# A change to a kernel

A Trainium2 kernel in Tile. Each change is traced through the code before it is run; then its result is given, and at the end why.

## The inputs

From the reference program:

~~~python
kernel_name = 'mk_xattn_seq_d4_seqx_r4_88f8f2'
~~~

The reference program's inputs, by name, type and shape:

~~~text
x: float32 [32, 128, 1024]
ctx_4096: float32 [32, 128, 1024]
mask_Bx1x4096_ff1: float32 [32, 1, 1024]
L0_xattn_W_in: float32 [384, 128]
L0_xattn_b_in: float32 [384]
L0_xattn_W_out: float32 [128, 128]
L0_xattn_b_out: float32 [128]
L1_xattn_Wq: float32 [1024, 1024]
L1_xattn_Aq: float32 [1024, 16]
L1_xattn_Bq: float32 [16, 1024]
L1_xattn_Wk: float32 [1024, 256]
L1_xattn_Ak: float32 [1024, 16]
L1_xattn_Bk: float32 [16, 256]
L1_xattn_Wv: float32 [1024, 256]
L1_xattn_Av: float32 [1024, 16]
L1_xattn_Bv: float32 [16, 256]
L1_xattn_Wo: float32 [1024, 1024]
L1_xattn_Ao: float32 [1024, 16]
L1_xattn_Bo: float32 [16, 1024]
L2_xattn_W_in: float32 [384, 128]
L2_xattn_b_in: float32 [384]
L2_xattn_W_out: float32 [128, 128]
L2_xattn_b_out: float32 [128]
L3_xattn_W1: float32 [6, 6]
L3_xattn_g1: float32 [6]
L3_xattn_b1: float32 [6]
L3_xattn_W2: float32 [3, 6]
L3_xattn_g2: float32 [3]
L3_xattn_b2: float32 [3]
L3_xattn_W3: float32 [1, 3]
L3_xattn_g3: float32 [1]
L3_xattn_b3: float32 [1]
~~~

## The kernel

This version passes the check below.

~~~python
import math
from contextlib import ExitStack
import concourse.bass as bass
import concourse.tile as tile
from concourse import mybir
from concourse.masks import make_identity
from concourse._compat import with_exitstack
F32 = mybir.dt.float32
U32 = mybir.dt.uint32
BF16 = mybir.dt.bfloat16
AF = mybir.ActivationFunctionType
ALU = mybir.AluOpType
AX = mybir.AxisListType
PSUM = bass.MemoryType.PSUM
DRAM = bass.MemoryType.DRAM
P = 128
B, C, T = 32, 128, 1024
NT = T // P
NH0, CH = 8, 64
DH0 = C // NH0
NCH = T // CH
NEG = -1000000000.0
EPS = 1e-05
NH1, NKV, HD = 32, 8, 32
KV = NKV * HD
R = 16
LORA = 2.0
KN = 30
KR = 32
TINY = 1e-20
LOWEST = -3.4028234663852886e38
CT = 2 * NT
NCK = B * NT // CT
CW = CT * KN
HALF_PI = math.pi / 2.0
def bcast(ap, axis, n):
    v = ap.unsqueeze(axis)
    shape = list(v.shape)
    shape[axis] = n
    return v.to_broadcast(shape)
@with_exitstack
def stacked_xattn_kernel(ctx: ExitStack, tc: tile.TileContext, io: dict, out: bass.AP):
    nc = tc.nc
    V, S, PE = nc.vector, nc.scalar, nc.tensor
    const = ctx.enter_context(tc.tile_pool(name="const", bufs=1))
    dram1 = ctx.enter_context(tc.tile_pool(name="dram1", bufs=1, space=DRAM))
    ident = const.tile([P, P], F32, name="ident")
    make_identity(nc, ident)
    mean_ones = const.tile([P, P], F32, name="mean_ones")
    V.memset(mean_ones, 1.0 / P)
    eps_t = const.tile([P, 1], F32, name="eps_t")
    V.memset(eps_t, EPS)
    NG = P // 4
    hl_d = dram1.tile([P, B, 2, NT * NG], BF16, name="hl_d")
    hi_d = dram1.tile([B * NT, KR, P], BF16, name="hi_d")
    quad = const.tile([P, 1], F32, name="quad")
    for q in range(4):
        V.memset(quad[32 * q : 32 * q + 32, :], 8.0 * q)
    att_d = dram1.tile([P, B * NT * KR], F32, name="att_d")
    x3_d = dram1.tile([P, B * NT * C], F32, name="x3_d")
    with ExitStack() as st:
        l3 = st.enter_context(tc.tile_pool(name="l3", bufs=1))
        kw = st.enter_context(tc.tile_pool(name="kw", bufs=2))
        kv_ = st.enter_context(tc.tile_pool(name="kv", bufs=3))
        w1p = st.enter_context(tc.tile_pool(name="w1p", bufs=1))
        pd_ps = st.enter_context(tc.tile_pool(name="pd_ps", bufs=2, space=PSUM))
        sm_ps = st.enter_context(tc.tile_pool(name="sm_ps", bufs=1, space=PSUM))
        g_ps = st.enter_context(tc.tile_pool(name="g_ps", bufs=1, space=PSUM))
        neg_one = l3.tile([P, 1], F32, name="neg_one")
        V.memset(neg_one, -1.0)
        neg_half = l3.tile([P, P], F32, name="neg_half")
        V.memset(neg_half, -0.5)
        co = l3.tile([P, B * NT * KN, 3], F32, name="co")
        cent = l3.tile([P, B * NT, 3], F32, name="cent")
        nc.sync.dma_start(cent, io["pts"].rearrange("(t p) i -> p t i", p=P))
        def small(name, n):
            t = l3.tile([P, n], F32, name=name)
            nc.sync.dma_start(t, io[name].partition_broadcast(P))
            return t
        W1, g1, b1 = small("W1", 36), small("g1", 6), small("b1", 6)
        W2, g2, b2 = small("W2", 18), small("g2", 3), small("b2", 3)
        W3, g3, b3 = small("W3", 3), small("g3", 1), small("b3", 1)
        u1 = l3.tile([P, 6, 3], F32, name="u1")
        ub = l3.tile([P, 6], F32, name="ub")
        W1v = W1.rearrange("p (j i) -> p j i", i=6)
        V.tensor_reduce(ub, W1v[:, :, 3:6], AX.X, ALU.add)
        V.tensor_scalar(ub, ub, 1.0 / 3.0, None, ALU.mult)
        V.tensor_tensor(u1, W1v[:, :, 0:3], W1v[:, :, 3:6], ALU.add)
        V.tensor_tensor(u1, u1, bcast(ub, 2, 3), ALU.subtract)
        ctab = l3.tile([P, 3, B, 3, NT], BF16, name="ctab")
        rest = l3.tile([P, B, 3, NT], F32, name="rest")
        V.tensor_copy(rest, cent.rearrange("p (b l) i -> p b i l", l=NT))
        for i in range(3):
            V.tensor_copy(ctab[:, i], rest)
            if i < 2:
                V.tensor_tensor(rest, rest, ctab[:, i], ALU.subtract)
        iota_p = l3.tile([P, 1], F32, name="iota_p")
        nc.gpsimd.iota(iota_p, pattern=[[0, 1]], base=0, channel_multiplier=1,
                       allow_small_or_imprecise_dtypes=True)
        iota_l = l3.tile([P, NT], F32, name="iota_l")
        nc.gpsimd.iota(iota_l, pattern=[[1, NT]], base=0, channel_multiplier=0,
                       allow_small_or_imprecise_dtypes=True)
        st1 = l3.tile([P, 6, NCK, 6], F32, name="st1")
        st2 = l3.tile([P, 3, NCK, 6], F32, name="st2")
        st3 = l3.tile([P, 1, NCK, 6], F32, name="st3")
        def work(tag):
            return w1p.tile([P, CW], F32, name=tag, tag=tag, bufs=2 if tag in "hqtw" else 1)
        def knn(b):
            p = kw.tile([P, T], F32, name="p")
            nc.sync.dma_start(p, io["ctx"][b])
            sq = kw.tile([P, T], F32, name="sq")
            S.activation(sq, p, AF.Square)
            xx_ps = sm_ps.tile([P, NT], F32, name="xx_ps")
            for t in range(NT):
                PE.matmul(xx_ps[:, t : t + 1], sq[:, t * P : t * P + P], neg_one, start=True, stop=True)
            idx = kw.tile([P, NT, KR], U32, name="idx")
            nxx = kw.tile([P, NT], F32, name="nxx")
            S.copy(nxx, xx_ps)
            for t in range(NT):
                pd = pd_ps.tile([P, T], F32, name="pd")
                for h in range(2):
                    s = slice(512 * h, 512 * h + 512)
                    PE.matmul(pd[:, s], p[:, t * P : t * P + P], p[:, s], start=True, stop=False)
                    PE.matmul(pd[:, s], neg_half, sq[:, s], start=False, stop=True)
                v = kv_.tile([P, T], F32, name="v")
                S.activation(v, pd, AF.Identity, bias=nxx[:, t : t + 1], scale=2.0)
                top = kv_.tile([P, 8], F32, name="top")
                for r in range(KR // 8):
                    ix = idx[:, t, 8 * r : 8 * r + 8]
                    V.max(top, v)
                    V.max_index(ix, top, v)
                    if r < KR // 8 - 1:
                        V.match_replace(v, top, v, LOWEST)
            n = slice(b * NT, (b + 1) * NT)
            ixt = kw.tile([P, NT, NG], U32, name="ixt")
            V.transpose(ixt.rearrange("p t g -> p (t g)"), idx.rearrange("p t k -> p (t k)"))
            u = kw.tile([P, NT, NG], U32, name="u")
            V.tensor_scalar(u, ixt, P - 1, None, ALU.bitwise_and)
            hl = kw.tile([P, 2, NT, NG], BF16, name="hl")
            V.tensor_copy(hl[:, 0], u)
            for q in range(4):
                h = slice(q * NG, q * NG + NG)
                nc.sync.dma_start(hi_d[n, :, h].rearrange("t k g -> k t g"), hl[h, 0])
            V.tensor_scalar(u, ixt, 7, None, ALU.logical_shift_right)
            V.tensor_scalar(hl[:, 1], u, quad, None, ALU.add)
            nc.sync.dma_start(hl_d[:, b], hl.rearrange("p e t g -> p e (t g)"))
            V.tensor_scalar(idx, idx, 7, None, ALU.logical_shift_right)
            lof = kw.tile([P, NT * KR], BF16, name="lof")
            V.tensor_copy(lof, idx.rearrange("p t k -> p (t k)"))
            el = kw.tile([P, NT * KR, NT], BF16, name="el", bufs=1)
            V.tensor_tensor(el, bcast(iota_l, 1, NT * KR), bcast(lof, 2, NT), ALU.is_equal)
            for t in range(NT):
                oh = kv_.tile([P, KN, P], BF16, name="oh", bufs=2)
                nc.sync.dma_start(
                    oh.rearrange("p k n -> p (k n)"),
                    hi_d[b * NT + t, 0:KN, :].rearrange("k n -> (k n)").partition_broadcast(P),
                )
                V.tensor_scalar(oh, oh, iota_p, None, ALU.is_equal)
                gps = g_ps.tile([P, 2, 512], F32, name="gps")
                for k in range(KN):
                    c0 = k % (KN // 2) * 3 * NT
                    for i in range(3):
                        PE.matmul(
                            gps[:, k // (KN // 2), c0 : c0 + 3 * NT],
                            oh[:, k, :],
                            ctab[:, i, b].rearrange("p i l -> p (i l)"),
                            start=(i == 0),
                            stop=(i == 2),
                        )
                sel = kv_.tile([P, KN, 3, NT], F32, name="sel", bufs=2)
                for h in range(2):
                    ks = slice(h * (KN // 2), (h + 1) * (KN // 2))
                    V.tensor_tensor(
                        sel[:, ks],
                        gps[:, h, 0 : 12 * KN].rearrange("p (k i l) -> p k i l", i=3, l=NT),
                        bcast(el[:, t * KR + ks.start : t * KR + ks.stop, :], 2, 3),
                        ALU.mult,
                    )
                V.tensor_reduce(co[:, (b * NT + t) * KN : (b * NT + t + 1) * KN, :], sel, AX.X, ALU.add)
        def atan2(dst, y, x, signed_x):
            ay, q, t = work("ay"), work("q"), work("t")
            S.activation(ay, y, AF.Abs)
            if signed_x:
                ax = work("ax")
                S.activation(ax, x, AF.Abs)
            else:
                ax = x
            V.tensor_tensor(q, ax, ay, ALU.max)
            V.reciprocal(q, q)
            V.tensor_tensor(t, ax, ay, ALU.min)
            V.tensor_tensor(q, q, t, ALU.mult)
            S.activation(q, q, AF.Arctan)
            V.tensor_tensor(t, ay, ax, ALU.is_gt)
            V.tensor_scalar(t, t, -2.0, None, ALU.mult)
            V.scalar_tensor_tensor(q, t, 1.0, q, ALU.add, ALU.mult)
            V.scalar_tensor_tensor(q, t, -HALF_PI / 2.0, q, ALU.mult, ALU.add)
            if signed_x:
                V.tensor_scalar(t, x, 0.0, -2.0, ALU.is_lt, ALU.mult)
                V.scalar_tensor_tensor(q, t, 1.0, q, ALU.add, ALU.mult)
                V.scalar_tensor_tensor(q, t, -HALF_PI, q, ALU.mult, ALU.add)
            V.tensor_scalar(t, y, 0.0, -2.0, ALU.is_lt, ALU.mult)
            V.scalar_tensor_tensor(dst, t, 1.0, q, ALU.add, ALU.mult)
        def sph(c):
            cols = slice(c * CW, c * CW + CW)
            cc = co[:, cols, :]
            rel = []
            for i in range(3):
                d = work(f"r{i}")
                V.tensor_tensor(
                    d.rearrange("p (t k) -> p t k", k=KN),
                    cc[:, :, i].rearrange("p (t k) -> p t k", k=KN),
                    bcast(cent[:, c * CT : c * CT + CT, i], 2, KN),
                    ALU.subtract,
                )
                rel.append(d)
            xr, yr, zr = rel
            s2, r2, w = work("s2"), work("rr"), work("w")
            S.activation(s2, xr, AF.Square)
            S.activation(w, yr, AF.Square)
            V.tensor_tensor(s2, s2, w, ALU.add)
            S.activation(w, zr, AF.Square)
            V.tensor_tensor(r2, s2, w, ALU.add)
            sxy = work("sxy")
            V.tensor_scalar(sxy, s2, TINY, None, ALU.max)
            S.activation(sxy, sxy, AF.Sqrt)
            V.tensor_scalar(w, r2, TINY, None, ALU.max)
            S.activation(cc[:, :, 0], w, AF.Sqrt)
            for y, x, q2 in ((zr, sxy, r2), (yr, xr, s2)):
                V.scalar_tensor_tensor(y, q2, TINY, y, ALU.is_ge, ALU.mult)
                V.scalar_tensor_tensor(x, q2, TINY, x, ALU.is_ge, ALU.mult)
                V.scalar_tensor_tensor(x, q2, TINY, x, ALU.is_lt, ALU.add)
            atan2(cc[:, :, 1], zr, sxy, False)
            atan2(cc[:, :, 2], yr, xr, True)
            for j in range(6):
                h = work("h")
                S.activation(h, cc[:, :, 0], AF.Copy, scale=u1[:, j, 0:1])
                for i in (1, 2):
                    V.scalar_tensor_tensor(h, cc[:, :, i], u1[:, j, i : i + 1], h, ALU.mult, ALU.add)
                V.bn_stats(st1[:, j, c, :], h)
        def bn_coefs(name, stats, n, g, bb):
            mv = l3.tile([P, n, 2], F32, name=f"mv_{name}")
            for j in range(n):
                V.bn_aggr(mv[:, j, :], stats[:, j, :, :].rearrange("p c s -> p (c s)"))
            mps = sm_ps.tile([P, 2 * n], F32, name=f"mps_{name}", tag="mps")
            mu = l3.tile([P, n], F32, name=f"mu_{name}")
            d = l3.tile([P, n], F32, name=f"d_{name}")
            a = l3.tile([P, n], F32, name=f"a_{name}")
            cst = l3.tile([P, n], F32, name=f"c_{name}")
            V.tensor_copy(d, mv[:, :, 0])
            PE.matmul(mps[:, 0:n], mean_ones, d, start=True, stop=True)
            V.tensor_copy(mu, mps[:, 0:n])
            V.tensor_tensor(d, d, mu, ALU.subtract)
            V.tensor_tensor(d, d, d, ALU.mult)
            V.tensor_tensor(d, d, mv[:, :, 1], ALU.add)
            PE.matmul(mps[:, n : 2 * n], mean_ones, d, start=True, stop=True)
            S.activation(a, mps[:, n : 2 * n], AF.Sqrt, bias=eps_t)
            V.reciprocal(a, a)
            V.tensor_tensor(a, a, g, ALU.mult)
            V.tensor_tensor(cst, mu, a, ALU.mult)
            V.tensor_tensor(cst, bb, cst, ALU.subtract)
            return a, cst
        def lrelu(dst, z):
            V.scalar_tensor_tensor(dst, z, 0.2, z, ALU.mult, ALU.max)
        for c in range(NCK):
            for b in (2 * c, 2 * c + 1):
                knn(b)
            if c:
                sph(c - 1)
        sph(NCK - 1)
        a1, c1 = bn_coefs("1", st1, 6, g1, b1)
        ua = l3.tile([P, 6, 3], F32, name="ua")
        V.tensor_tensor(ua, u1, bcast(a1, 2, 3), ALU.mult)
        for c in range(NCK):
            cc = co[:, c * CW : c * CW + CW, :]
            acc = [work(f"r{i}") for i in range(3)]
            for j in range(6):
                z = work("h")
                S.activation(z, cc[:, :, 0], AF.Identity, scale=ua[:, j, 0:1], bias=c1[:, j : j + 1])
                for i in (1, 2):
                    V.scalar_tensor_tensor(z, cc[:, :, i], ua[:, j, i : i + 1], z, ALU.mult, ALU.add)
                y = work("q")
                lrelu(y, z)
                for i in range(3):
                    wij = W2[:, 6 * i + j : 6 * i + j + 1]
                    if j == 0:
                        S.activation(acc[i], y, AF.Copy, scale=wij)
                    else:
                        dst = cc[:, :, i] if j == 5 else acc[i]
                        V.scalar_tensor_tensor(dst, y, wij, acc[i], ALU.mult, ALU.add)
            for i in range(3):
                V.bn_stats(st2[:, i, c, :], cc[:, :, i])
        a2, c2 = bn_coefs("2", st2, 3, g2, b2)
        for c in range(NCK):
            cc = co[:, c * CW : c * CW + CW, :]
            acc = work("r0")
            for i in range(3):
                z = work("h")
                S.activation(z, cc[:, :, i], AF.Identity, scale=a2[:, i : i + 1], bias=c2[:, i : i + 1])
                y = work("q")
                lrelu(y, z)
                if i == 0:
                    S.activation(acc, y, AF.Copy, scale=W3[:, 0:1])
                else:
                    dst = cc[:, :, 0] if i == 2 else acc
                    V.scalar_tensor_tensor(dst, y, W3[:, i : i + 1], acc, ALU.mult, ALU.add)
            V.bn_stats(st3[:, 0, c, :], cc[:, :, 0])
        a3, c3 = bn_coefs("3", st3, 1, g3, b3)
        for c in range(NCK):
            cc = co[:, c * CW : c * CW + CW, :]
            z, y = work("h"), work("q")
            S.activation(z, cc[:, :, 0], AF.Identity, scale=a3, bias=c3)
            lrelu(y, z)
            yv = y.rearrange("p (t k) -> p t k", k=KN)
            mx = kw.tile([P, CT], F32, name="mx3")
            V.tensor_reduce(mx, yv, AX.X, ALU.max)
            V.tensor_tensor(yv, yv, bcast(mx, 2, KN), ALU.subtract)
            S.activation(y, y, AF.Exp)
            sm = kw.tile([P, CT], F32, name="sm3")
            V.tensor_reduce(sm, yv, AX.X, ALU.add)
            V.reciprocal(sm, sm)
            yp = kw.tile([P, CT, KR], F32, name="yp")
            V.memset(yp[:, :, KN:KR], 0.0)
            V.tensor_tensor(yp[:, :, 0:KN], yv, bcast(sm, 2, KN), ALU.mult)
            nc.sync.dma_start(att_d[:, c * CT * KR : (c + 1) * CT * KR], yp.rearrange("p t k -> p (t k)"))
    lay = ExitStack()
    wts = lay.enter_context(tc.tile_pool(name="wts", bufs=1))
    ins = lay.enter_context(tc.tile_pool(name="ins", bufs=2))
    act = lay.enter_context(tc.tile_pool(name="act", bufs=5))
    wk = lay.enter_context(tc.tile_pool(name="wk", bufs=2))
    tn = lay.enter_context(tc.tile_pool(name="tn", bufs=4))
    mm_ps = lay.enter_context(tc.tile_pool(name="mm_ps", bufs=2, space=PSUM))
    sc_ps = lay.enter_context(tc.tile_pool(name="sc_ps", bufs=2, space=PSUM))
    tr_ps = lay.enter_context(tc.tile_pool(name="tr_ps", bufs=2, space=PSUM))
    o_ps = lay.enter_context(tc.tile_pool(name="o_ps", bufs=2, space=PSUM))
    hmask = wts.tile([P, NH0], F32, name="hmask")
    V.tensor_reduce(hmask, ident.rearrange("p (h d) -> p h d", d=DH0), AX.X, ALU.add)
    vmask = wts.tile([P, C], F32, name="vmask")
    vm = wts.tile([P, 2], F32, name="vm")
    V.tensor_reduce(vm, ident.rearrange("p (h k) -> p h k", k=CH), AX.X, ALU.add)
    V.tensor_copy(
        vmask.rearrange("p (g h d) -> p g h d", h=2, d=DH0),
        bcast(bcast(vm, 1, NH0 // 2), 3, DH0),
    )
    lw = {}
    for L in (0, 2):
        wi = wts.tile([P, 3 * C], F32, name=f"wi{L}")
        nc.sync.dma_start(wi, io[f"WiT{L}"])
        wo = wts.tile([P, C], F32, name=f"wo{L}")
        nc.sync.dma_start(wo, io[f"WoT{L}"])
        bi = wts.tile([P, 3], F32, name=f"bi{L}")
        nc.sync.dma_start(bi, io[f"bi{L}"])
        bo = wts.tile([P, 1], F32, name=f"bo{L}")
        nc.sync.dma_start(bo, io[f"bo{L}"])
        lw[L] = (wi, wo, bi, bo)
    NKB = T // P
    wq = wts.tile([P, NKB, T], F32, name="wq")
    nc.sync.dma_start(wq, io["Wq"].rearrange("(k p) n -> p k n", p=P))
    wkk = wts.tile([P, NKB, KV], F32, name="wkk")
    nc.sync.dma_start(wkk, io["Wk"].rearrange("(k p) n -> p k n", p=P))
    wv = wts.tile([P, NKB, KV], F32, name="wv")
    nc.sync.dma_start(wv, io["Wv"].rearrange("(k p) n -> p k n", p=P))
    wo1 = wts.tile([P, NKB, T], F32, name="wo1")
    nc.sync.dma_start(wo1, io["Wo"].rearrange("(k p) n -> p k n", p=P))
    for nm, w, n in (("q", wq, T), ("k", wkk, KV), ("v", wv, KV), ("o", wo1, T)):
        at = act.tile([R, T], F32, name=f"at_{nm}", tag="a4")
        nc.sync.dma_start(at, io[f"A{nm}T"])
        bt = act.tile([R, n], F32, name=f"bt_{nm}", tag="a4")
        nc.sync.dma_start(bt, io[f"B{nm}"])
        step = min(n, 512)
        for kb in range(NKB):
            lhs = at[:, kb * P : kb * P + P]
            for n0 in range(0, n, step):
                ps = mm_ps.tile([P, step], F32, name="lora_ps", tag="mm")
                PE.matmul(ps, lhs, bt[:, n0 : n0 + step], start=True, stop=True)
                V.scalar_tensor_tensor(
                    w[:, kb, n0 : n0 + step], ps, LORA, w[:, kb, n0 : n0 + step], ALU.mult, ALU.add
                )
    def softmax_rows(s, nh, scale):
        n = s.shape[2]
        S.activation(s, s, AF.Exp, scale=scale)
        sm = tn.tile([P, nh], F32, name="sm", tag=f"sm{nh}")
        V.tensor_reduce(sm, s, AX.X, ALU.add)
        V.reciprocal(sm, sm)
        V.tensor_tensor(s, s, bcast(sm, 2, n), ALU.mult)
    def transposed(s4):
        ps = tr_ps.tile([P, 4, P], F32, name="tr", tag="tr")
        for j in range(4):
            PE.transpose(ps[:, j, :], s4[:, j * P : j * P + P], ident)
        return ps
    def chunk_attention(L, cx, mrow, mbias, xin):
        wi, wo, bi, bo = lw[L]
        q = act.tile([P, T], F32, name="q", tag="a4")
        k = act.tile([P, T], F32, name="k", tag="a4")
        for n, dst in ((0, q), (1, k)):
            for h in range(2):
                ps = mm_ps.tile([P, 512], F32, name="qk_ps", tag="mm")
                PE.matmul(ps, wi[:, n * C : n * C + C], cx[:, 512 * h : 512 * h + 512], start=True, stop=True)
                S.activation(dst[:, 512 * h : 512 * h + 512], ps, AF.Identity, bias=bi[:, n : n + 1])
        vb = wk.tile([P, NCH, C], F32, name="vb", bufs=1)
        for g in range(NCH // 4):
            ps = mm_ps.tile([P, 4, C], F32, name="v_ps", tag="mm")
            for j in range(4):
                c0 = (4 * g + j) * CH
                for d in range(2):
                    PE.matmul(
                        ps[d * CH : d * CH + CH, j, :], cx[:, c0 : c0 + CH], wi[:, 2 * C : 3 * C], start=True, stop=True
                    )
            V.tensor_tensor(vb[:, 4 * g : 4 * g + 4, :], ps, bcast(vmask, 1, 4), ALU.mult)
        ot = act.tile([P, T], F32, name="ot", tag="a4")
        for h in range(2):
            ops = o_ps.tile([P, 512], F32, name="o0_ps", tag="o")
            for pr in range(NCH // 4):
                cp = h * (NCH // 2) + 2 * pr
                kb = wk.tile([P, 2, NH0, CH], F32, name="kb")
                V.tensor_tensor(
                    kb,
                    bcast(k[:, cp * CH : cp * CH + 2 * CH].rearrange("p (c n) -> p c n", n=CH), 2, NH0),
                    bcast(bcast(hmask, 1, 2), 3, CH),
                    ALU.mult,
                )
                sps = sc_ps.tile([P, NH0, CH], F32, name="s0_ps", tag="sc")
                for d in range(2):
                    PE.matmul(
                        sps[d * CH : d * CH + CH, :, :],
                        q[:, (cp + d) * CH : (cp + d) * CH + CH],
                        kb[:, d, :, :],
                        start=True,
                        stop=True,
                    )
                s = wk.tile([P, NH0, CH], F32, name="s0", tag="s", bufs=3)
                V.scalar_tensor_tensor(
                    s, sps, 1.0 / math.sqrt(DH0), bcast(mbias[:, cp // 2, :], 1, NH0), ALU.mult, ALU.add
                )
                mx = tn.tile([P, NH0], F32, name="mx0")
                V.tensor_reduce(mx, s, AX.X, ALU.max)
                V.tensor_tensor(s, s, bcast(mx, 2, CH), ALU.subtract)
                softmax_rows(s, NH0, 1.0)
                tps = transposed(s.rearrange("p h k -> p (h k)"))
                pt = wk.tile([P, 4, P], F32, name="pt0", tag="pt")
                S.copy(pt, tps)
                for d in range(2):
                    o0 = (2 * pr + d) * CH
                    for hp in range(4):
                        PE.matmul(
                            ops[hp * 32 : hp * 32 + 32, o0 : o0 + CH],
                            vb[:, cp + d, hp * 32 : hp * 32 + 32],
                            pt[:, hp, d * CH : d * CH + CH],
                            start=True,
                            stop=True,
                        )
            S.activation(ot[:, 512 * h : 512 * h + 512], ops, AF.Identity, bias=bi[:, 2:3])
        y = act.tile([P, T], F32, name="y", tag="a4")
        stt = tn.tile([P, 2, 6], F32, name="ln_st")
        for h in range(2):
            s = slice(512 * h, 512 * h + 512)
            ps = mm_ps.tile([P, 512], F32, name="out_ps", tag="mm")
            PE.matmul(ps, wo, ot[:, s], start=True, stop=True)
            V.scalar_tensor_tensor(y[:, s], ps, bo, mrow[:, s], ALU.add, ALU.mult)
            V.tensor_tensor(y[:, s], y[:, s], xin[:, s], ALU.add)
            V.bn_stats(stt[:, h, :], y[:, s])
        mv = tn.tile([P, 2], F32, name="ln_mv")
        V.bn_aggr(mv, stt.rearrange("p h s -> p (h s)"))
        rs = tn.tile([P, 1], F32, name="ln_rs")
        S.activation(rs, mv[:, 1:2], AF.Sqrt, bias=eps_t)
        V.reciprocal(rs, rs)
        V.tensor_scalar(y, y, mv[:, 0:1], rs, ALU.subtract, ALU.mult)
        return y
    def grouped_attention(x1, cxt):
        xt = act.tile([P, NKB, P], F32, name="xt", tag="a4")
        for h in range(2):
            S.copy(xt[:, 4 * h : 4 * h + 4, :], transposed(x1[:, 512 * h : 512 * h + 512]))
        qt = act.tile([P, 8, P], F32, name="qt", tag="a4")
        for G in range(2):
            ps = mm_ps.tile([P, 4, P], F32, name="q1_ps", tag="mm")
            for i in range(4):
                for kb in range(NKB):
                    PE.matmul(
                        ps[:, i, :],
                        wq[:, kb, (4 * G + i) * P : (4 * G + i) * P + P],
                        xt[:, kb, :],
                        start=(kb == 0),
                        stop=(kb == NKB - 1),
                    )
            S.copy(qt[:, 4 * G : 4 * G + 4, :], ps)
        kt = wk.tile([P, 2, P], F32, name="kt", bufs=1)
        ps = mm_ps.tile([P, 2, P], F32, name="k1_ps", tag="mm")
        for G in range(2):
            for kb in range(NKB):
                PE.matmul(
                    ps[:, G, :], wkk[:, kb, G * P : G * P + P], cxt[:, kb, :], start=(kb == 0), stop=(kb == NKB - 1)
                )
        S.copy(kt, ps)
        vt = wk.tile([P, KV], F32, name="vt", bufs=1)
        ps = mm_ps.tile([P, KV], F32, name="v1_ps", tag="mm")
        for kb in range(NKB):
            PE.matmul(ps, cxt[:, kb, :], wv[:, kb, :], start=(kb == 0), stop=(kb == NKB - 1))
        S.copy(vt, ps)
        ct = act.tile([P, 8, P], F32, name="ct", tag="a4")
        for G in range(2):
            ops = o_ps.tile([P, 4, P], F32, name="o1_ps", tag="o")
            for m in range(4):
                rows = slice(m * HD, m * HD + HD)
                sps = sc_ps.tile([P, 4, P], F32, name="s1_ps", tag="sc")
                for i in range(4):
                    PE.matmul(sps[:, i, :], qt[rows, 4 * G + i, :], kt[rows, G, :], start=True, stop=True)
                mx = tn.tile([P, 4], F32, name="mx1")
                V.tensor_reduce(mx, sps, AX.X, ALU.max)
                s = wk.tile([P, 4, P], F32, name="s1", tag="s", bufs=3)
                V.tensor_tensor(s, sps, bcast(mx, 2, P), ALU.subtract)
                softmax_rows(s, 4, 1.0 / math.sqrt(HD))
                tps = transposed(s.rearrange("p i t -> p (i t)"))
                pt = wk.tile([P, 4, P], F32, name="pt1", tag="pt")
                S.copy(pt, tps)
                g = 4 * G + m
                PE.matmul(ops[rows, :, :], vt[:, g * HD : g * HD + HD], pt, start=True, stop=True)
            S.copy(ct[:, 4 * G : 4 * G + 4, :], ops)
        x2 = act.tile([P, T], F32, name="x2", tag="a4")
        for h in range(2):
            s = slice(512 * h, 512 * h + 512)
            ps = mm_ps.tile([P, 512], F32, name="o2_ps", tag="mm")
            for kb in range(8):
                PE.matmul(ps, ct[:, kb, :], wo1[:, kb, s], start=(kb == 0), stop=(kb == 7))
            V.tensor_tensor(x2[:, s], ps, x1[:, s], ALU.add)
        return x2
    def layers(b):
        cx = ins.tile([P, T], F32, name="cx")
        nc.sync.dma_start(cx, io["ctx"][b])
        xin = ins.tile([P, T], F32, name="xin", bufs=1)
        nc.sync.dma_start(xin, io["x"][b])
        cxt = ins.tile([P, NKB, P], F32, name="cxt", bufs=1)
        nc.sync.dma_start(cxt, io["ctxT"][b].rearrange("(k p) s -> p k s", p=P))
        mrow = ins.tile([P, T], F32, name="mrow", bufs=1)
        nc.sync.dma_start(mrow, io["mask"][b].partition_broadcast(P))
        mb = ins.tile([P, NCH // 2, CH], F32, name="mb", bufs=1)
        for d in range(2):
            h = slice(d * CH, d * CH + CH)
            mv = mrow[h, :].rearrange("p (a d n) -> p a d n", d=2, n=CH)[:, :, d, :]
            V.tensor_scalar(mb[h, :, :], mv, 0.0, 1.0, ALU.is_gt, ALU.subtract)
        V.tensor_scalar(mb, mb, -NEG, None, ALU.mult)
        x1 = chunk_attention(0, cx, mrow, mb, xin)
        x2 = grouped_attention(x1, cxt)
        x3 = chunk_attention(2, cx, mrow, mb, x2)
        x3t = ins.tile([P, NT, C], F32, name="x3t")
        for h in range(2):
            S.copy(x3t[:, 4 * h : 4 * h + 4, :], transposed(x3[:, 512 * h : 512 * h + 512]))
        nc.sync.dma_start(x3_d[:, b * NT * C : (b + 1) * NT * C], x3t.rearrange("p t c -> p (t c)"))
    for b in range(B):
        layers(b)
    lay.close()
    ag = ctx.enter_context(tc.tile_pool(name="ag", bufs=1))
    ab = ctx.enter_context(tc.tile_pool(name="ab", bufs=2))
    at_ps = ctx.enter_context(tc.tile_pool(name="at_ps", bufs=2, space=PSUM))
    po_ps = ctx.enter_context(tc.tile_pool(name="po_ps", bufs=2, space=PSUM))
    iot_hi = ag.tile([P, P, NG], BF16, name="iot_hi")
    nc.gpsimd.iota(iot_hi, pattern=[[1, P], [0, NG]], base=0, channel_multiplier=0,
                   allow_small_or_imprecise_dtypes=True)
    iot_lo = ag.tile([P, 32, NG], BF16, name="iot_lo")
    nc.gpsimd.iota(iot_lo, pattern=[[1, 32], [0, NG]], base=0, channel_multiplier=0,
                   allow_small_or_imprecise_dtypes=True)
    def sums(b):
        x3t = ab.tile([P, NT, C], F32, name="x3t")
        nc.sync.dma_start(x3t, x3_d[:, b * NT * C : (b + 1) * NT * C])
        at = ab.tile([P, NT * KR], F32, name="att")
        nc.sync.dma_start(at, att_d[:, b * NT * KR : (b + 1) * NT * KR])
        hl = ab.tile([P, 2, NT, NG], BF16, name="hl")
        nc.sync.dma_start(hl.rearrange("p e t g -> p e (t g)"), hl_d[:, b])
        att = ab.tile([P, NT * KR], F32, name="attt")
        V.transpose(att, at)
        ap = ab.tile([P, 3, NT * KR], BF16, name="ap")
        for i in range(3):
            V.tensor_copy(ap[:, i, :], att)
            if i < 2:
                V.tensor_tensor(att, att, ap[:, i, :], ALU.subtract)
        for T4 in range(NT // 4):
            po = po_ps.tile([P, 4, C], F32, name="po")
            for t4 in range(4):
                t = 4 * T4 + t4
                oh = ab.tile([P, P, NG], BF16, name="oh")
                V.tensor_tensor(oh, iot_hi, bcast(hl[:, 0, t, :], 1, P), ALU.is_equal)
                wm = ab.tile([P, 32, NG], BF16, name="wm")
                V.tensor_tensor(wm, iot_lo, bcast(hl[:, 1, t, :], 1, 32), ALU.is_equal)
                wp = ab.tile([P, 3, 32, NG], BF16, name="wp")
                for i in range(3):
                    V.tensor_tensor(
                        wp[:, i, :, :], wm, bcast(ap[:, i, t * NG : (t + 1) * NG], 1, 32), ALU.mult
                    )
                ps = at_ps.tile([P, NG, 32], F32, name="at_ps")
                for g in range(NG):
                    for i in range(3):
                        PE.matmul(ps[:, g, :], oh[:, :, g], wp[:, i, :, g], start=(i == 0), stop=(i == 2))
                wt = ab.tile([P, NT, 4, NG], F32, name="wt")
                S.copy(wt, ps.rearrange("p g (q l) -> p l q g", l=NT))
                for l in range(NT):
                    PE.matmul(
                        po[:, t4, :],
                        wt[:, l, :, :].rearrange("p q g -> p (q g)"),
                        x3t[:, l, :],
                        start=(l == 0),
                        stop=(l == NT - 1),
                    )
            y = ab.tile([P, 4, C], F32, name="yo")
            V.tensor_tensor(y, po, x3t[:, 4 * T4 : 4 * T4 + 4, :], ALU.add)
            nc.sync.dma_start(out[b].rearrange("(t p) c -> p t c", p=P)[:, 4 * T4 : 4 * T4 + 4, :], y)
    for b in range(B):
        sums(b)
def kernel(**inputs):
    import numpy as np
    import concourse.bacc as bacc
    from concourse.bass_utils import run_bass_kernel_spmd
    a = {k: np.asarray(v) for k, v in inputs.items()}
    c = a["ctx_4096"]
    arrays = {
        "x": a["x"],
        "ctx": c,
        "ctxT": c.transpose(0, 2, 1),
        "pts": c[:, :3, :].transpose(0, 2, 1).reshape(B * T, 3),
        "mask": a["mask_Bx1x4096_ff1"].reshape(B, T),
    }
    for L in (0, 2):
        arrays[f"WiT{L}"] = a[f"L{L}_xattn_W_in"].T
        arrays[f"WoT{L}"] = a[f"L{L}_xattn_W_out"].T
        arrays[f"bi{L}"] = a[f"L{L}_xattn_b_in"].reshape(3, C).T
        arrays[f"bo{L}"] = a[f"L{L}_xattn_b_out"].reshape(C, 1)
    def by_blocks(w):
        return w.reshape(2, 4, 4, HD, -1).transpose(0, 2, 1, 3, 4).reshape(w.shape)
    for n in "qkvo":
        W, A, Bm = (a[f"L1_xattn_{m}{n}"] for m in "WAB")
        if n == "q":
            W, Bm = by_blocks(W.T).T, by_blocks(Bm.T).T
        if n == "o":
            W, A = by_blocks(W), by_blocks(A)
        arrays[f"W{n}"], arrays[f"A{n}T"], arrays[f"B{n}"] = W, A.T, Bm
    for n in ("W1", "g1", "b1", "W2", "g2", "b2", "W3", "g3", "b3"):
        arrays[n] = a[f"L3_xattn_{n}"].reshape(-1)
    nc = bacc.Bacc("TRN2", target_bir_lowering=False, num_devices=1)
    feed, io = {}, {}
    for name, v in arrays.items():
        v = np.ascontiguousarray(v)
        feed[f"in_{name}"] = v
        io[name] = nc.dram_tensor(f"in_{name}", v.shape, mybir.dt.from_np(v.dtype), kind="ExternalInput").ap()
    out = nc.dram_tensor("out", (B, T, C), F32, kind="ExternalOutput").ap()
    with tile.TileContext(nc) as tc:
        stacked_xattn_kernel(tc, io, out)
    r = run_bass_kernel_spmd(nc, [feed], core_ids=[0])
    return np.ascontiguousarray(np.asarray(r.results[0]["out"]).transpose(0, 2, 1))
~~~

## The check

Each version is built for the chip and then run in the instruction-level simulator with its race detector on. The run must end, and the outputs must be finite and agree with the reference within bounds. A version can fail by a data race, a semaphore race, a deadlock, NaN or inf, wrong values, a read of memory that it has not written, or a refusal by the build. The simulator fills memory that was never written with NaN and refuses most reads of bytes that still belong to an earlier tile. Tile gives a tile its slot at its first write; tiles of one tag take their slots in the order in which the code first writes them, while other ready work may be reordered; a deadlock over slots is found when the kernel is built. The race detector takes semaphore waits and drains, with what follows from them, as order. Queue order serves between TensorE's matmuls and transposes, except in the row-tile case below; on another engine it does not order a compute instruction's write after an earlier compute instruction's read, whatever the distance. It also counts as data races, when nothing orders them, two engines on one PSUM bank and 32-partition quadrant, reads included; two matmuls from different row tiles of one tiling mode into one bank and quadrant; and two Pool instructions in which different Q7 cores both read or both write the same 16 partitions, the cores being counted from each operand's start partition. A wait on an engine's compute instruction covers its earlier compute instructions. Most reads of SBUF or PSUM bytes last written under another tensor's name are refused, padding included.

## Change 1, to the kernel above

~~~diff
--- before.py
+++ after.py
@@ -325,22 +325,30 @@
     lay = ExitStack()
     wts = lay.enter_context(tc.tile_pool(name="wts", bufs=1))
     ins = lay.enter_context(tc.tile_pool(name="ins", bufs=2))
-    act = lay.enter_context(tc.tile_pool(name="act", bufs=5))
+    act = lay.enter_context(tc.tile_pool(name="act", bufs=6))
     wk = lay.enter_context(tc.tile_pool(name="wk", bufs=2))
     tn = lay.enter_context(tc.tile_pool(name="tn", bufs=4))
     mm_ps = lay.enter_context(tc.tile_pool(name="mm_ps", bufs=2, space=PSUM))
     sc_ps = lay.enter_context(tc.tile_pool(name="sc_ps", bufs=2, space=PSUM))
     tr_ps = lay.enter_context(tc.tile_pool(name="tr_ps", bufs=2, space=PSUM))
     o_ps = lay.enter_context(tc.tile_pool(name="o_ps", bufs=2, space=PSUM))
-    hmask = wts.tile([P, NH0], F32, name="hmask")
-    V.tensor_reduce(hmask, ident.rearrange("p (h d) -> p h d", d=DH0), AX.X, ALU.add)
-    vmask = wts.tile([P, C], F32, name="vmask")
-    vm = wts.tile([P, 2], F32, name="vm")
-    V.tensor_reduce(vm, ident.rearrange("p (h k) -> p h k", k=CH), AX.X, ALU.add)
-    V.tensor_copy(
-        vmask.rearrange("p (g h d) -> p g h d", h=2, d=DH0),
-        bcast(bcast(vm, 1, NH0 // 2), 3, DH0),
-    )
+    m_half = wts.tile([P, 1], F32, name="m_half")
+    V.memset(m_half, -0.5)
+    pm = wts.tile([P, 2], F32, name="pm")
+    V.tensor_reduce(pm, ident.rearrange("p (g h d) -> p h g d", h=2, d=DH0), AX.XY, ALU.add)
+    half = wts.tile([6, P], BF16, name="half")
+    parts, left = [], NEG * math.sqrt(DH0)
+    for i in range(3):
+        m, e = math.frexp(left)
+        parts.append(math.ldexp(float(int(m * 256)), e - 8))
+        left -= parts[i]
+    assert left == 0.0
+    for d in range(2):
+        hb = wts.tile([P, 3, P], BF16, name=f"hb{d}")
+        V.memset(hb, 0.0)
+        for i in range(3):
+            V.memset(hb[:, i, d * CH : d * CH + CH], parts[i])
+            nc.sync.dma_start(half[3 * d + i : 3 * d + i + 1, :], hb[0:1, i, :])
     lw = {}
     for L in (0, 2):
         wi = wts.tile([P, 3 * C], F32, name=f"wi{L}")
@@ -351,7 +359,9 @@
         nc.sync.dma_start(bi, io[f"bi{L}"])
         bo = wts.tile([P, 1], F32, name=f"bo{L}")
         nc.sync.dma_start(bo, io[f"bo{L}"])
-        lw[L] = (wi, wo, bi, bo)
+        bk = wts.tile([P, 2], F32, name=f"bk{L}")
+        V.tensor_scalar(bk, pm, bi[:, 1:2], None, ALU.mult)
+        lw[L] = (wi, wo, bi, bo, bk)
     NKB = T // P
     wq = wts.tile([P, NKB, T], F32, name="wq")
     nc.sync.dma_start(wq, io["Wq"].rearrange("(k p) n -> p k n", p=P))
@@ -375,80 +385,102 @@
                 V.scalar_tensor_tensor(
                     w[:, kb, n0 : n0 + step], ps, LORA, w[:, kb, n0 : n0 + step], ALU.mult, ALU.add
                 )
-    def softmax_rows(s, nh, scale):
-        n = s.shape[2]
-        S.activation(s, s, AF.Exp, scale=scale)
-        sm = tn.tile([P, nh], F32, name="sm", tag=f"sm{nh}")
-        V.tensor_reduce(sm, s, AX.X, ALU.add)
-        V.reciprocal(sm, sm)
-        V.tensor_tensor(s, s, bcast(sm, 2, n), ALU.mult)
+    vbs, vts = [], []
+    for i in range(2):
+        vb = wts.tile([P, NCH, NH0 // 2, 2 * DH0 + 2], F32, name=f"vb{i}")
+        V.memset(vb, 0.0)
+        for h in range(2):
+            V.memset(vb[h * CH : h * CH + CH, :, :, 2 * DH0 + h : 2 * DH0 + h + 1], 1.0)
+        vbs.append(vb)
+        vt = wts.tile([P, NKV, HD + 1], F32, name=f"vt{i}")
+        V.memset(vt, 1.0)
+        vts.append(vt)
     def transposed(s4):
         ps = tr_ps.tile([P, 4, P], F32, name="tr", tag="tr")
         for j in range(4):
             PE.transpose(ps[:, j, :], s4[:, j * P : j * P + P], ident)
         return ps
-    def chunk_attention(L, cx, mrow, mbias, xin):
-        wi, wo, bi, bo = lw[L]
+    def weights_of(sps, nh, scale):
+        n = sps.shape[2]
+        mx = tn.tile([P, nh], F32, name="mx", tag=f"mx{nh}")
+        V.tensor_reduce(mx, sps, AX.X, ALU.max)
+        s = wk.tile([P, nh, n], F32, name="s", tag="s", bufs=3)
+        V.tensor_tensor(s, sps, bcast(mx, 2, n), ALU.subtract)
+        S.activation(s, s, AF.Exp, scale=scale)
+        pt = wk.tile([P, 4, P], F32, name="pt", tag="pt", bufs=3)
+        S.copy(pt, transposed(s.rearrange("p h k -> p (h k)")))
+        return pt
+    def chunk_attention(L, cx, mrow, mkey, xin, vb):
+        wi, wo, bi, bo, bk = lw[L]
         q = act.tile([P, T], F32, name="q", tag="a4")
-        k = act.tile([P, T], F32, name="k", tag="a4")
-        for n, dst in ((0, q), (1, k)):
-            for h in range(2):
-                ps = mm_ps.tile([P, 512], F32, name="qk_ps", tag="mm")
-                PE.matmul(ps, wi[:, n * C : n * C + C], cx[:, 512 * h : 512 * h + 512], start=True, stop=True)
-                S.activation(dst[:, 512 * h : 512 * h + 512], ps, AF.Identity, bias=bi[:, n : n + 1])
-        vb = wk.tile([P, NCH, C], F32, name="vb", bufs=1)
-        for g in range(NCH // 4):
-            ps = mm_ps.tile([P, 4, C], F32, name="v_ps", tag="mm")
-            for j in range(4):
-                c0 = (4 * g + j) * CH
-                for d in range(2):
+        k = wk.tile([P, 2, T], F32, name="k")
+        for h in range(2):
+            s = slice(512 * h, 512 * h + 512)
+            ps = mm_ps.tile([P, 512], F32, name="q_ps", tag="mm")
+            PE.matmul(ps, wi[:, 0:C], cx[:, s], start=True, stop=True)
+            S.activation(q[:, s], ps, AF.Identity, bias=bi[:, 0:1])
+            ps = mm_ps.tile([P, 512], F32, name="k_ps", tag="mm")
+            PE.matmul(ps, wi[:, C : 2 * C], cx[:, s], start=True, stop=True)
+            for e in range(2):
+                S.activation(k[:, e, s], ps, AF.Identity, bias=bk[:, e : e + 1], scale=pm[:, e : e + 1])
+        wvh = wi[:, 2 * C : 3 * C].rearrange("p (g h d) -> p h g d", h=2, d=DH0)
+        for g in range(2):
+            ps = mm_ps.tile([P, NCH // 2, NH0 // 2, DH0], F32, name="v_ps", tag="mm")
+            for j in range(NCH // 2):
+                c0 = (g * (NCH // 2) + j) * CH
+                for e in range(2):
                     PE.matmul(
-                        ps[d * CH : d * CH + CH, j, :], cx[:, c0 : c0 + CH], wi[:, 2 * C : 3 * C], start=True, stop=True
+                        ps[e * CH : e * CH + CH, j, :, :], cx[:, c0 : c0 + CH], wvh[:, e], start=True, stop=True
                     )
-            V.tensor_tensor(vb[:, 4 * g : 4 * g + 4, :], ps, bcast(vmask, 1, 4), ALU.mult)
+            for e in range(2):
+                h = slice(e * CH, e * CH + CH)
+                S.copy(vb[h, g * (NCH // 2) : (g + 1) * (NCH // 2), :, e * DH0 : (e + 1) * DH0], ps[h])
         ot = act.tile([P, T], F32, name="ot", tag="a4")
         for h in range(2):
-            ops = o_ps.tile([P, 512], F32, name="o0_ps", tag="o")
+            on = wk.tile([P, 4, C], F32, name="on")
             for pr in range(NCH // 4):
-                cp = h * (NCH // 2) + 2 * pr
-                kb = wk.tile([P, 2, NH0, CH], F32, name="kb")
-                V.tensor_tensor(
-                    kb,
-                    bcast(k[:, cp * CH : cp * CH + 2 * CH].rearrange("p (c n) -> p c n", n=CH), 2, NH0),
-                    bcast(bcast(hmask, 1, 2), 3, CH),
-                    ALU.mult,
-                )
+                a = h * (NCH // 4) + pr
                 sps = sc_ps.tile([P, NH0, CH], F32, name="s0_ps", tag="sc")
                 for d in range(2):
-                    PE.matmul(
-                        sps[d * CH : d * CH + CH, :, :],
-                        q[:, (cp + d) * CH : (cp + d) * CH + CH],
-                        kb[:, d, :, :],
-                        start=True,
-                        stop=True,
-                    )
-                s = wk.tile([P, NH0, CH], F32, name="s0", tag="s", bufs=3)
-                V.scalar_tensor_tensor(
-                    s, sps, 1.0 / math.sqrt(DH0), bcast(mbias[:, cp // 2, :], 1, NH0), ALU.mult, ALU.add
-                )
-                mx = tn.tile([P, NH0], F32, name="mx0")
-                V.tensor_reduce(mx, s, AX.X, ALU.max)
-                V.tensor_tensor(s, s, bcast(mx, 2, CH), ALU.subtract)
-                softmax_rows(s, NH0, 1.0)
-                tps = transposed(s.rearrange("p h k -> p (h k)"))
-                pt = wk.tile([P, 4, P], F32, name="pt0", tag="pt")
-                S.copy(pt, tps)
+                    t0 = (2 * a + d) * CH
+                    for g in range(NH0 // 2):
+                        r = slice(32 * g, 32 * g + 32)
+                        PE.matmul(
+                            sps[d * CH : d * CH + CH, 2 * g : 2 * g + 2, :],
+                            q[r, t0 : t0 + CH],
+                            k[r, :, t0 : t0 + CH],
+                            start=True,
+                            stop=False,
+                        )
+                PE.matmul(sps, half, bcast(mkey[:, a, :], 1, NH0), start=False, stop=True)
+                pt = weights_of(sps, NH0, 1.0 / math.sqrt(DH0))
+                if pr % 2 == 0:
+                    ops = o_ps.tile([P, 2, NH0 // 2, 2 * DH0 + 2], F32, name="o0_ps", tag="o")
                 for d in range(2):
-                    o0 = (2 * pr + d) * CH
-                    for hp in range(4):
+                    for hp in range(NH0 // 2):
                         PE.matmul(
-                            ops[hp * 32 : hp * 32 + 32, o0 : o0 + CH],
-                            vb[:, cp + d, hp * 32 : hp * 32 + 32],
+                            ops[d * CH : d * CH + CH, pr % 2, hp, :],
                             pt[:, hp, d * CH : d * CH + CH],
+                            vb[:, 2 * a + d, hp, :],
                             start=True,
                             stop=True,
                         )
-            S.activation(ot[:, 512 * h : 512 * h + 512], ops, AF.Identity, bias=bi[:, 2:3])
+                if pr % 2 == 1:
+                    o = ops.rearrange("p a h n -> p (a h) n")
+                    rc = tn.tile([P, NH0, 2], F32, name="rc0")
+                    V.reciprocal(rc, o[:, :, 2 * DH0 :])
+                    V.tensor_tensor(
+                        on[:, pr - 1 : pr + 1, :].rearrange("p a (h e d) -> p (a h) e d", e=2, d=DH0),
+                        o[:, :, 0 : 2 * DH0].rearrange("p h (e d) -> p h e d", d=DH0),
+                        bcast(rc, 3, DH0),
+                        ALU.mult,
+                    )
+            S.activation(
+                ot[:, 512 * h : 512 * h + 512],
+                transposed(on.rearrange("p a c -> p (a c)")),
+                AF.Identity,
+                bias=bi[:, 2:3],
+            )
         y = act.tile([P, T], F32, name="y", tag="a4")
         stt = tn.tile([P, 2, 6], F32, name="ln_st")
         for h in range(2):
@@ -456,16 +488,16 @@
             ps = mm_ps.tile([P, 512], F32, name="out_ps", tag="mm")
             PE.matmul(ps, wo, ot[:, s], start=True, stop=True)
             V.scalar_tensor_tensor(y[:, s], ps, bo, mrow[:, s], ALU.add, ALU.mult)
-            V.tensor_tensor(y[:, s], y[:, s], xin[:, s], ALU.add)
+            nc.gpsimd.tensor_tensor(y[:, s], y[:, s], xin[:, s], ALU.add)
             V.bn_stats(stt[:, h, :], y[:, s])
         mv = tn.tile([P, 2], F32, name="ln_mv")
         V.bn_aggr(mv, stt.rearrange("p h s -> p (h s)"))
         rs = tn.tile([P, 1], F32, name="ln_rs")
-        S.activation(rs, mv[:, 1:2], AF.Sqrt, bias=eps_t)
-        V.reciprocal(rs, rs)
+        nc.gpsimd.tensor_scalar(rs, mv[:, 1:2], EPS, None, ALU.add)
+        nc.gpsimd.tensor_tensor(rs, rs, m_half, ALU.pow)
         V.tensor_scalar(y, y, mv[:, 0:1], rs, ALU.subtract, ALU.mult)
         return y
-    def grouped_attention(x1, cxt):
+    def grouped_attention(x1, cxt, vt):
         xt = act.tile([P, NKB, P], F32, name="xt", tag="a4")
         for h in range(2):
             S.copy(xt[:, 4 * h : 4 * h + 4, :], transposed(x1[:, 512 * h : 512 * h + 512]))
@@ -482,7 +514,7 @@
                         stop=(kb == NKB - 1),
                     )
             S.copy(qt[:, 4 * G : 4 * G + 4, :], ps)
-        kt = wk.tile([P, 2, P], F32, name="kt", bufs=1)
+        kt = wk.tile([P, 2, P], F32, name="kt")
         ps = mm_ps.tile([P, 2, P], F32, name="k1_ps", tag="mm")
         for G in range(2):
             for kb in range(NKB):
@@ -490,30 +522,33 @@
                     ps[:, G, :], wkk[:, kb, G * P : G * P + P], cxt[:, kb, :], start=(kb == 0), stop=(kb == NKB - 1)
                 )
         S.copy(kt, ps)
-        vt = wk.tile([P, KV], F32, name="vt", bufs=1)
-        ps = mm_ps.tile([P, KV], F32, name="v1_ps", tag="mm")
+        ps = mm_ps.tile([P, NKV, HD], F32, name="v1_ps", tag="mm")
         for kb in range(NKB):
             PE.matmul(ps, cxt[:, kb, :], wv[:, kb, :], start=(kb == 0), stop=(kb == NKB - 1))
-        S.copy(vt, ps)
+        S.copy(vt[:, :, 0:HD], ps)
+        on = act.tile([P, 2, 4, 4, HD], F32, name="on1", tag="a4")
         ct = act.tile([P, 8, P], F32, name="ct", tag="a4")
         for G in range(2):
-            ops = o_ps.tile([P, 4, P], F32, name="o1_ps", tag="o")
             for m in range(4):
                 rows = slice(m * HD, m * HD + HD)
                 sps = sc_ps.tile([P, 4, P], F32, name="s1_ps", tag="sc")
                 for i in range(4):
                     PE.matmul(sps[:, i, :], qt[rows, 4 * G + i, :], kt[rows, G, :], start=True, stop=True)
-                mx = tn.tile([P, 4], F32, name="mx1")
-                V.tensor_reduce(mx, sps, AX.X, ALU.max)
-                s = wk.tile([P, 4, P], F32, name="s1", tag="s", bufs=3)
-                V.tensor_tensor(s, sps, bcast(mx, 2, P), ALU.subtract)
-                softmax_rows(s, 4, 1.0 / math.sqrt(HD))
-                tps = transposed(s.rearrange("p i t -> p (i t)"))
-                pt = wk.tile([P, 4, P], F32, name="pt1", tag="pt")
-                S.copy(pt, tps)
-                g = 4 * G + m
-                PE.matmul(ops[rows, :, :], vt[:, g * HD : g * HD + HD], pt, start=True, stop=True)
-            S.copy(ct[:, 4 * G : 4 * G + 4, :], ops)
+                pt = weights_of(sps, 4, 1.0 / math.sqrt(HD))
+                if m % 2 == 0:
+                    ops = o_ps.tile([P, 2, 4, HD + 1], F32, name="o1_ps", tag="o")
+                for i in range(4):
+                    PE.matmul(ops[:, m % 2, i, :], pt[:, i, :], vt[:, 4 * G + m, :], start=True, stop=True)
+                if m % 2 == 1:
+                    rc = tn.tile([P, 2, 4], F32, name="rc1")
+                    V.reciprocal(rc, ops[:, :, :, HD])
+                    V.tensor_tensor(
+                        on[:, G, :, m - 1 : m + 1, :].rearrange("p i m d -> p m i d"),
+                        ops[:, :, :, 0:HD],
+                        bcast(rc, 3, HD),
+                        ALU.mult,
+                    )
+            S.copy(ct[:, 4 * G : 4 * G + 4, :], transposed(on[:, G].rearrange("p i m d -> p (i m d)")))
         x2 = act.tile([P, T], F32, name="x2", tag="a4")
         for h in range(2):
             s = slice(512 * h, 512 * h + 512)
@@ -525,22 +560,24 @@
     def layers(b):
         cx = ins.tile([P, T], F32, name="cx")
         nc.sync.dma_start(cx, io["ctx"][b])
-        xin = ins.tile([P, T], F32, name="xin", bufs=1)
+        xin = ins.tile([P, T], F32, name="xin")
         nc.sync.dma_start(xin, io["x"][b])
-        cxt = ins.tile([P, NKB, P], F32, name="cxt", bufs=1)
+        cxt = ins.tile([P, NKB, P], F32, name="cxt")
         nc.sync.dma_start(cxt, io["ctxT"][b].rearrange("(k p) s -> p k s", p=P))
-        mrow = ins.tile([P, T], F32, name="mrow", bufs=1)
+        mrow = ins.tile([P, T], F32, name="mrow")
         nc.sync.dma_start(mrow, io["mask"][b].partition_broadcast(P))
-        mb = ins.tile([P, NCH // 2, CH], F32, name="mb", bufs=1)
+        mk = ins.tile([6, NCH // 2, CH], F32, name="mk")
         for d in range(2):
-            h = slice(d * CH, d * CH + CH)
-            mv = mrow[h, :].rearrange("p (a d n) -> p a d n", d=2, n=CH)[:, :, d, :]
-            V.tensor_scalar(mb[h, :, :], mv, 0.0, 1.0, ALU.is_gt, ALU.subtract)
-        V.tensor_scalar(mb, mb, -NEG, None, ALU.mult)
-        x1 = chunk_attention(0, cx, mrow, mb, xin)
-        x2 = grouped_attention(x1, cxt)
-        x3 = chunk_attention(2, cx, mrow, mb, x2)
-        x3t = ins.tile([P, NT, C], F32, name="x3t")
+            nc.sync.dma_start(
+                mk[3 * d : 3 * d + 3],
+                io["mask"][b].rearrange("(a d n) -> d a n", d=2, n=CH)[d].partition_broadcast(3),
+            )
+        mkey = ins.tile([6, NCH // 2, CH], BF16, name="mkey")
+        V.tensor_scalar(mkey, mk, 0.0, None, ALU.is_le)
+        x1 = chunk_attention(0, cx, mrow, mkey, xin, vbs[0])
+        x2 = grouped_attention(x1, cxt, vts[b % 2])
+        x3 = chunk_attention(2, cx, mrow, mkey, x2, vbs[1])
+        x3t = ins.tile([P, NT, C], F32, name="x3t", bufs=1)
         for h in range(2):
             S.copy(x3t[:, 4 * h : 4 * h + 4, :], transposed(x3[:, 512 * h : 512 * h + 512]))
         nc.sync.dma_start(x3_d[:, b * NT * C : (b + 1) * NT * C], x3t.rearrange("p t c -> p (t c)"))
~~~

### Trace

1. The hunks, in order.
- Pools and constants: `act` goes from 5 to 6 slots. `hmask`, `vmask` and `vm` are replaced by `m_half`, `pm`, `half` [6,128] bf16 and `hb0`, `hb1`.
- `bk{L}` = `pm` times the key bias.
- `softmax_rows` is removed. Persistent `vb0`, `vb1`, `vt0`, `vt1` and `weights_of` are added, and tag `pt` gets 3 slots.
- `chunk_attention`: `k` becomes a `wk` tile [128,2,1024]. The score matmuls contract over 32 partitions into `sps` with `start=True, stop=False`, followed by a mask matmul. New `ops`, `on` and `rc0`.
- The residual add and `rs` move to GpSimd.
- `grouped_attention`: `kt` gets 2 slots, `vt` is persistent, and `on1`, `rc1` and a new `ops` appear.
- `layers`: `xin`, `cxt` and `mrow` get 2 slots, `mk` and `mkey` replace `mb`, and `x3t` gets 1 slot.

2. Does SBUF overflow in the layer phase? Bytes per partition follow.
- `const`: 512+512+32+32 = 1088.
- `wts` weights: `wq` and `wo1` 65536, `wkk` and `wv` 16384, `wi` 3072, `wo` 1024.
- `wts` small tiles: `bi`, `bo`, `bk` 192; `m_half`, `pm` 64; `half` 256; `hb` 1536.
- `wts` persistent values: `vb` 16·4·34·4 = 8704 twice, 17408; `vt` 8·33·4 = 1056 twice, 2112. The `wts` sum is 107584.
- `ins`: `cx`, `xin`, `cxt`, `mrow` 32768; `mk` 4096; `mkey` 2048; `x3t` 4096. Sum 43008.
- `act`: 6·4096 = 24576.
- `wk`: `k` 16384, `on` 4096, `s` 6144, `pt` 6144, `kt` 2048. Sum 34816.
- `tn`, four slots each: `mx8` 128, `mx4` 128, `rc0` 256, `rc1` 128, `ln_st` 256, `ln_mv` 128, `ln_rs` 128. Sum 1152.

The total is 212224. The Trainium skill, "SBUF — State Buffer", gives about 208 KiB usable, which is 212992. That leaves about 600 bytes, provided small tiles pad to 32 bytes. It fits, narrowly.

3. Does PSUM still fit? `v_ps` is 8·4·16 = 512 fp32, one bank. `o0_ps` is 2·4·34 = 272, `o1_ps` is 2·4·33 = 264, and `sps` is 512. Four pools of two slots make 8 banks, so the count is unchanged.

4. Is there a slot deadlock? On tag `a4` the `grouped_attention` phase holds `x1`, `xt`, `qt`, `on1`, `ct` and `x2`. `xt` is free after the `qt` matmuls and `qt` after the last scores, so at most five tiles are live against six slots. On tag `o`, `ops` is written at `pr` 0 and 1 and drained at `pr` 1, and the next `ops` takes the second slot. Tag `tr` is emptied by a ScalarE instruction directly after each `transposed`. No cycle forms.

5. Are the constants written before use?
- `parts`: 1e9·4 = 2^11·5^9, and 5^9 = 1953125 needs 21 bits, so three 8-bit pieces leave zero and the assert holds.
- All six rows of `half` come by DMA from `hb[0:1, i, :]`, which is memset in full.
- `mk[0:3]` and `mk[3:6]` cover all six partitions, and `mkey` is computed from partition 0.
- `vb` and `vt` are memset whole before their first read. `on` is covered by `pr` 1 (slices 0:2) and `pr` 3 (slices 2:4). `on1[:, G]` is covered by `m` 1 and 3.

No unwritten read appears in these tiles.

6. Does the key masking match? `pm[p, e]` is 1 when (p // 16) % 2 == e, so `k[:, e]` keeps only the heads of parity e. Rows `32g:32g+32` hold heads 2g and 2g+1, and the output `2 * g : 2 * g + 2` places head 2g+e correctly. The arithmetic of a single score matmul is right.

7. The score loop, run by hand for b=0, L=0, h=0, pr=0, a=0. `sps` is one tile in one bank.
- d=0, g=0: operands `q[0:32, 0:64]` and `k[0:32, :, 0:64]`, output partitions 0–63, columns 0–127.
- d=0, g=1: operands on partitions 32–63, output partitions 0–63, columns 128–255.
- g=2 reads partitions 64–95 and g=3 reads 96–127, into columns 256–383 and 384–511 of the same partitions.
- d=1 repeats this on output partitions 64–127.

The Trainium skill, "TensorE: Matmul & The Clock Gate", says the row tile follows the start partition of the operands and that matmuls in distinct row groups run concurrently. So g=0 to 3 are four row tiles of one 32×64 tiling mode, issued back to back into one bank, quadrants 0 and 1.

Does anything order them? All four are TensorE writes to the same tile, where Tile gives queue order only. No wait, drain or other engine's access lies between `g` and `g+1`. The check excludes queue order across row tiles and names this case as a data race. The removed matmul used all 128 partitions of `q` and `kb`, so it had no such pair. In `grouped_attention` each `m` takes its own `sps` tile, which separates the row tiles there. The race is present in the first chunk pair and on every schedule.

8. Do the accumulation flags hold in the same loop? Every score matmul has `start=True`. The Trainium skill, "PSUM — Partial Sum Buffer", says such a matmul clears the written-bits of the whole bank on the quadrants it writes.
- After d=0, g=3, only columns 384–511 have their bits set on quadrants 0 and 1, and the same holds after d=1 on quadrants 2 and 3.
- `PE.matmul(sps, half, bcast(mkey...), start=False, stop=True)` then adds on columns 384–511 but overwrites columns 0–383.

Heads 0 to 5 lose their scores and keep only the mask term. On a chip this gives finite wrong values, and it comes after the matmuls of step 7.

9. The remaining matmuls. The `v_ps` matmuls and the `ops` matmuls read all 128 partitions, so they share one row tile. Each has `start=True, stop=True` and nothing accumulates onto them, so cleared bits do no harm. In `vb`, column 32+e holds ones on partitions 64e to 64e+63, which yields the softmax denominator of head 2hp+e. The denominator is at least 1 after the max subtraction, so `V.reciprocal(rc, ...)` stays finite. `V.tensor_tensor` there takes one PSUM input only, since `rc` is in SBUF.

10. The GpSimd instructions. `y`, `xin`, `mv`, `rs` and `m_half` are all SBUF tiles starting at partition 0, so no PSUM operand reaches GpSimd. In the two consecutive instructions on `rs`, each core keeps its own 16 partitions. Whether `ALU.pow` is accepted on GpSimd, the Trainium skill does not say.

11. Weighing. A build refusal is possible from the narrow SBUF margin or from `ALU.pow`, but the printed lines show neither. Two faults are certain. The row-tile conflict on `sps` arises at d=0, g=1 of the first chunk pair, while the overwritten scores arise seven matmuls later. The run is expected to stop on a data race between matmuls of different row tiles in one PSUM bank and quadrant.

Verdict before the run: it fails with a data race (chance of passing: 2 in 100).

### Result

The version failed with a data race.

~~~text
PsumBankConflict: PSUM bank conflict (core 0): PE WRITE(s0_ps_34487) and the earlier PE WRITE(s0_ps_34487) both use PSUM bank 2, partitions 0-31, and nothing orders them: the earlier instruction is PE instruction #47435 and engine PE is only synchronized with PE instructions through #47417. PSUM collision: two Tensor Engine matmuls from different row tiles (stationary operands at SBUF partitions 0 and 32, tiling mode 32x64) write the same PSUM bank quadrant (partitions 0-63 and 0-63) without ordering. The PE array runs different row tiles of one tiling mode concurrently; on trn2 this is NRT error 1004 (PSUM_COLLISION) at 4 or more fp32 columns per matmul and silently wrong sums at 1-2 columns.
Prior Instruction I-34488 :  PE Matmult out=[dt.float32@s0_ps_34487_set:[[512, 64], [1, 128]]] in=[dt.float32@k_34432_set:[[2048, 32], [1024, 2], [1, 64]], dt.float32@q_34431_set:[[1024, 32], [1, 64]]] start_tensor_calc=True stop_tensor_calc=False tile_size=(32, 64) tile_position=(0, 0) 
Current Instruction I-34489 :  PE Matmult out=[dt.float32@s0_ps_34487_set+128:[[512, 64], [1, 128]]] in=[dt.float32@k_34432_set+65536:[[2048, 32], [1024, 2], [1, 64]], dt.float32@q_34431_set+32768:[[1024, 32], [1, 64]]] start_tensor_calc=True stop_tensor_calc=False tile_size=(32, 64) tile_position=(32, 0) 
~~~

## Why change 1 failed

Another version passed the same check. Against the failing version (the hunks that bear on the fault; one other is left out):

~~~diff
--- before.py
+++ after.py
@@ -329,9 +329,8 @@
     wk = lay.enter_context(tc.tile_pool(name="wk", bufs=2))
     tn = lay.enter_context(tc.tile_pool(name="tn", bufs=4))
     mm_ps = lay.enter_context(tc.tile_pool(name="mm_ps", bufs=2, space=PSUM))
-    sc_ps = lay.enter_context(tc.tile_pool(name="sc_ps", bufs=2, space=PSUM))
+    sc_ps = lay.enter_context(tc.tile_pool(name="sc_ps", bufs=4, space=PSUM))
     tr_ps = lay.enter_context(tc.tile_pool(name="tr_ps", bufs=2, space=PSUM))
-    o_ps = lay.enter_context(tc.tile_pool(name="o_ps", bufs=2, space=PSUM))
     m_half = wts.tile([P, 1], F32, name="m_half")
     V.memset(m_half, -0.5)
     pm = wts.tile([P, 2], F32, name="pm")
@@ -437,44 +436,46 @@
                 S.copy(vb[h, g * (NCH // 2) : (g + 1) * (NCH // 2), :, e * DH0 : (e + 1) * DH0], ps[h])
         ot = act.tile([P, T], F32, name="ot", tag="a4")
         for h in range(2):
-            on = wk.tile([P, 4, C], F32, name="on")
-            for pr in range(NCH // 4):
-                a = h * (NCH // 4) + pr
-                sps = sc_ps.tile([P, NH0, CH], F32, name="s0_ps", tag="sc")
+            sps = [sc_ps.tile([P, 4, 2, CH], F32, name="s0_ps", tag="sc") for g in range(4)]
+            for pr in range(4):
                 for d in range(2):
-                    t0 = (2 * a + d) * CH
-                    for g in range(NH0 // 2):
+                    t0 = (8 * h + 2 * pr + d) * CH
+                    for g in range(4):
                         r = slice(32 * g, 32 * g + 32)
                         PE.matmul(
-                            sps[d * CH : d * CH + CH, 2 * g : 2 * g + 2, :],
+                            sps[g][d * CH : d * CH + CH, pr, :, :],
                             q[r, t0 : t0 + CH],
                             k[r, :, t0 : t0 + CH],
-                            start=True,
+                            start=(pr == 0),
                             stop=False,
                         )
-                PE.matmul(sps, half, bcast(mkey[:, a, :], 1, NH0), start=False, stop=True)
-                pt = weights_of(sps, NH0, 1.0 / math.sqrt(DH0))
-                if pr % 2 == 0:
-                    ops = o_ps.tile([P, 2, NH0 // 2, 2 * DH0 + 2], F32, name="o0_ps", tag="o")
-                for d in range(2):
-                    for hp in range(NH0 // 2):
+            for g in range(4):
+                PE.matmul(sps[g], half, bcast(mkey[:, 4 * h : 4 * h + 4, :], 2, 2), start=False, stop=True)
+            on = wk.tile([P, 4, C], F32, name="on")
+            for g in range(4):
+                pt = weights_of(sps[g].rearrange("p a e n -> p (a e) n"), NH0, 1.0 / math.sqrt(DH0))
+                if g % 2 == 0:
+                    ops = mm_ps.tile([P, 2, 4, 2 * DH0 + 2], F32, name="o0_ps", tag="mm")
+                for pr in range(4):
+                    for d in range(2):
                         PE.matmul(
-                            ops[d * CH : d * CH + CH, pr % 2, hp, :],
-                            pt[:, hp, d * CH : d * CH + CH],
-                            vb[:, 2 * a + d, hp, :],
+                            ops[d * CH : d * CH + CH, g % 2, pr, :],
+                            pt[:, pr, d * CH : d * CH + CH],
+                            vb[:, 8 * h + 2 * pr + d, g, :],
                             start=True,
                             stop=True,
                         )
-                if pr % 2 == 1:
-                    o = ops.rearrange("p a h n -> p (a h) n")
-                    rc = tn.tile([P, NH0, 2], F32, name="rc0")
-                    V.reciprocal(rc, o[:, :, 2 * DH0 :])
-                    V.tensor_tensor(
-                        on[:, pr - 1 : pr + 1, :].rearrange("p a (h e d) -> p (a h) e d", e=2, d=DH0),
-                        o[:, :, 0 : 2 * DH0].rearrange("p h (e d) -> p h e d", d=DH0),
-                        bcast(rc, 3, DH0),
-                        ALU.mult,
-                    )
+                if g % 2 == 1:
+                    rc = tn.tile([P, 2, 4, 2], F32, name="rc0")
+                    V.reciprocal(rc, ops[:, :, :, 2 * DH0 :])
+                    for j in range(2):
+                        c0 = (g - 1 + j) * 2 * DH0
+                        V.tensor_tensor(
+                            on[:, :, c0 : c0 + 2 * DH0].rearrange("p a (e d) -> p a e d", d=DH0),
+                            ops[:, j, :, 0 : 2 * DH0].rearrange("p a (e d) -> p a e d", d=DH0),
+                            bcast(rc[:, j], 3, DH0),
+                            ALU.mult,
+                        )
             S.activation(
                 ot[:, 512 * h : 512 * h + 512],
                 transposed(on.rearrange("p a c -> p (a c)")),
~~~

The fault is the `g` loop of score matmuls in `chunk_attention`. `q[r, t0 : t0 + CH]` and `k[r, :, t0 : t0 + CH]` with `r = slice(32 * g, 32 * g + 32)` put each `g` on its own row tile, while every output is a slice of the one-bank tile `sps`. I-34488 (g=0, tile position (0, 0)) writes columns 0–127. I-34489 (g=1, position (32, 0), offset +128) follows on the same partitions 0–63 with no wait between.

The deciding rule is in the message: different row tiles of one tiling mode may not write one bank and quadrant unordered, even at disjoint columns. The message gives error 1004 on trn2 from 4 fp32 columns per matmul. These write 128, so a chip would be harmed too. The replaced matmul read all 128 partitions, a single row tile.

The repair is a real cure. `sps = [sc_ps.tile(...) for g in range(4)]` with `sps[g][...]` gives each row tile its own bank. `sc_ps` gets `bufs=4` and `o_ps` goes, leaving 2+4+2 = 8 banks.

The trace's second fault, overwritten scores (not run), is absent from the passing version. There `start=(pr == 0)` clears each bank's quadrants once, so the `half` matmul adds on all 512 columns.

The trace in hindsight. The forecast was right. Step 7 decided it, and step 11 named the pair that the message reports, d=0 with g=0 and g=1. 

The result settles two open doubts for the build only. Step 2's margin of about 600 bytes assumed 32-byte padding, and the kernel was built. Step 10 left `ALU.pow` on GpSimd open. The build accepted it and the printed hunks of the passing version do not touch it, which settles nothing about the chip. Step 8's overwritten scores were not run, since the race stopped the simulation first. No step rested on left-out lines.

To carry over. If a later matmul accumulates over that bank, also check which columns still have their written-bits after each `start=True`.
